# A change to a kernel

A Trainium2 kernel in Tile for eight cores. Each change is traced through the code before it is run; then its result is given, and at the end why.

## The reference

~~~python
import numpy as np
import jax
import jax.numpy as jnp
def _softmax(x, axis=-1):
    return jax.nn.softmax(x, axis=axis)
def _gelu(x):
    return jax.nn.gelu(x, approximate=True)
def _silu(x):
    return jax.nn.silu(x)
def _sigmoid(x):
    return jax.nn.sigmoid(x)
def _layernorm(x, axis=-1, eps=1e-5):
    m = jnp.mean(x, axis=axis, keepdims=True)
    v = jnp.var(x, axis=axis, keepdims=True)
    return (x - m) / jnp.sqrt(v + eps)
def _scatter_add(tgt, idx, src, axis=0):
    return tgt.at[idx].add(src)
def _segment_sum(src, seg, n):
    return jax.ops.segment_sum(src, seg, n)
kernel_name = 'mk_adj_resnorm_d2_adj_128_c4e846'
def setup_float32(seed: int = 0):
    np.random.seed(seed)
    _w = jnp.asarray
    def _rec_inputs():
        import jax
        import jax.numpy as jnp
        _gk = jax.random.key(0)
        x = -0.0003929 + 0.9999 * jax.random.normal(jax.random.fold_in(_gk, 1), (16, 1024, 128), jnp.float32)
        _a = jax.random.bernoulli(jax.random.fold_in(_gk, 2), 0.015625, (1024, 1024))
        _a = jnp.logical_or(_a, jnp.swapaxes(_a, -1, -2))
        _a = jnp.logical_or(_a, jnp.eye(1024, dtype=bool))
        _af = _a.astype(jnp.float32)
        _af = _af * jax.random.uniform(jax.random.fold_in(_gk, 3), (1024, 1024), jnp.float32, 0.05, 0.00012207)
        adj = _af
        return x, adj
    x, adj = _rec_inputs()
    def _L0_gnn_setup():
        import jax, jax.numpy as jnp
        import numpy as np
        key = jax.random.key(0)
        k1, k2, k3, k4 = jax.random.split(key, 4)
        B, N, F_in, F_out = (16, 8192, 128, 128)
        x = jax.random.normal(k1, (B, N, F_in), dtype=jnp.float32)
        adj = jax.random.uniform(k2, (N, N), dtype=jnp.float32) / N
        stdv = 1.0 / np.sqrt(F_in)
        weight = jax.random.uniform(k3, (F_in, F_out), dtype=jnp.float32, minval=-stdv, maxval=stdv)
        bias = jax.random.uniform(k4, (F_out,), dtype=jnp.float32, minval=-stdv, maxval=stdv)
        return {'x': x, 'adj': adj, 'weight': weight, 'bias': bias}
    _L0_gnn_all = _L0_gnn_setup()
    _L0_gnn_in = {k: v for k, v in _L0_gnn_all.items() if k in ('weight', 'bias', )}
    del _L0_gnn_all
    def _L1_gnn_setup():
        import jax, jax.numpy as jnp
        import numpy as np
        B, N, D = (32, 1024, 128)
        TIME_STEP = 5
        key = jax.random.key(0)
        ks = jax.random.split(key, 12)
        s2 = 1.0 / np.sqrt(2 * D)
        s1 = 1.0 / np.sqrt(D)
        return {'input': jax.random.normal(ks[0], (B, N, D), jnp.float32), 'in_matrix': jax.random.uniform(ks[1], (N, N), jnp.float32), 'out_matrix': jax.random.uniform(ks[2], (N, N), jnp.float32), 'w3_w': jax.random.normal(ks[3], (D, 2 * D), jnp.float32) * s2, 'w3_b': jnp.zeros((D,), jnp.float32), 'u3_w': jax.random.normal(ks[4], (D, D), jnp.float32) * s1, 'u3_b': jnp.zeros((D,), jnp.float32), 'w4_w': jax.random.normal(ks[5], (D, 2 * D), jnp.float32) * s2, 'w4_b': jnp.zeros((D,), jnp.float32), 'w5_w': jax.random.normal(ks[6], (D, 2 * D), jnp.float32) * s2, 'w5_b': jnp.zeros((D,), jnp.float32), 'u5_w': jax.random.normal(ks[7], (D, D), jnp.float32) * s1, 'u5_b': jnp.zeros((D,), jnp.float32), 'time_step': TIME_STEP}
    _L1_gnn_all = _L1_gnn_setup()
    _L1_gnn_in = {k: v for k, v in _L1_gnn_all.items() if k in ('w3_w', 'w3_b', 'u3_w', 'u3_b', 'w4_w', 'w4_b', 'w5_w', 'w5_b', 'u5_w', 'u5_b', )}
    del _L1_gnn_all
    return {
        "x": x,
        "adj": adj,
        "L0_gnn_weight": _L0_gnn_in["weight"],
        "L0_gnn_bias": _L0_gnn_in["bias"],
        "L1_gnn_w3_w": _L1_gnn_in["w3_w"],
        "L1_gnn_w3_b": _L1_gnn_in["w3_b"],
        "L1_gnn_u3_w": _L1_gnn_in["u3_w"],
        "L1_gnn_u3_b": _L1_gnn_in["u3_b"],
        "L1_gnn_w4_w": _L1_gnn_in["w4_w"],
        "L1_gnn_w4_b": _L1_gnn_in["w4_b"],
        "L1_gnn_w5_w": _L1_gnn_in["w5_w"],
        "L1_gnn_w5_b": _L1_gnn_in["w5_b"],
        "L1_gnn_u5_w": _L1_gnn_in["u5_w"],
        "L1_gnn_u5_b": _L1_gnn_in["u5_b"],
    }
def reference_float32(x, adj, L0_gnn_weight, L0_gnn_bias, L1_gnn_w3_w, L1_gnn_w3_b, L1_gnn_u3_w, L1_gnn_u3_b, L1_gnn_w4_w, L1_gnn_w4_b, L1_gnn_w5_w, L1_gnn_w5_b, L1_gnn_u5_w, L1_gnn_u5_b):
    import jax
    import jax.numpy as jnp
    def _L0_gnn_ref(x, adj, weight, bias):
        import jax, jax.numpy as jnp
        import numpy as np
        support = jnp.einsum('bnf,fo->bno', x, weight)
        output = jnp.einsum('nm,bmo->bno', adj, support)
        return output + bias
    def _L1_gnn_ref(input, in_matrix, out_matrix, w3_w, w3_b, u3_w, u3_b, w4_w, w4_b, w5_w, w5_b, u5_w, u5_b, time_step):
        import jax, jax.numpy as jnp
        import numpy as np
        B, N, D = (32, 1024, 128)
        TIME_STEP = 5
        def step(h, _):
            m_in = jnp.einsum('nm,bmd->bnd', in_matrix, h)
            m_out = jnp.einsum('nm,bmd->bnd', out_matrix, h)
            av = jnp.concatenate([m_in, m_out], axis=-1)
            u3 = h @ u3_w.T + u3_b
            z = jax.nn.sigmoid(av @ w3_w.T + w3_b + u3)
            r = jax.nn.sigmoid(av @ w4_w.T + w4_b + u3)
            hv = jnp.tanh(av @ w5_w.T + w5_b + (r * h @ u5_w.T + u5_b))
            h = (1.0 - z) * h + z * hv
            return (h, None)
        h, _ = jax.lax.scan(step, input, None, length=time_step)
        return h
    x = _layernorm(x + _L0_gnn_ref(x, adj, L0_gnn_weight, L0_gnn_bias), axis=-1)
    x = _layernorm(x + _L1_gnn_ref(x, adj, adj, L1_gnn_w3_w, L1_gnn_w3_b, L1_gnn_u3_w, L1_gnn_u3_b, L1_gnn_w4_w, L1_gnn_w4_b, L1_gnn_w5_w, L1_gnn_w5_b, L1_gnn_u5_w, L1_gnn_u5_b, 5), axis=-1)
    return x
def setup_inputs():
    return {k: jnp.asarray(v).astype(jnp.bfloat16) for k, v in setup_float32(0).items()}
def reference(**inputs):
    out = reference_float32(**{k: v.astype(jnp.float32) for k, v in inputs.items()})
    return jax.tree.map(lambda v: v.astype(jnp.bfloat16), out)
~~~

## The kernel

This version passes the check below.

~~~python
import concourse.bass as bass
from concourse import mybir
from concourse.kernels.custom_comms.operand import get_peer_info
from concourse.libnrt import PhysicalAddress, logical_to_physical_core_id
from concourse.masks import make_identity
BF16 = mybir.dt.bfloat16
F32 = mybir.dt.float32
ACTF = mybir.ActivationFunctionType
ALU = mybir.AluOpType
ET = mybir.EngineType
N = 1024
D = 128
KB = 8
STEPS = 5
EPS = 1e-5
def rank_address(arm, rank):
    logical = arm.logical - arm.logical % 8 + rank
    return PhysicalAddress.from_phys(logical_to_physical_core_id(logical, arm.node_id_4), node_id=arm.node_id_4)
def input_shard_spec():
    return {"x": (("core_a", "core_b", "hbm"), None, None)}
def kernel(tc, ins, outs):
    nc = tc.nc
    out = outs[0]
    x = ins["x"]
    with (
        tc.sbuf_pool(name="const", bufs=1) as const,
        tc.sbuf_pool(name="work", bufs=2) as work,
        tc.sbuf_pool(name="state", bufs=1) as state,
        tc.psum_pool(name="pbig", bufs=3) as pbig,
        tc.psum_pool(name="prz", bufs=2) as prz,
        tc.psum_pool(name="phv", bufs=2) as phv,
        tc.psum_pool(name="ptr", bufs=1) as ptr,
    ):
        adjT = [const.tile([128, KB, 512], BF16, name=f"adjT{j}") for j in range(2)]
        xs = [const.tile([128, KB, D], BF16, name=f"x{b}") for b in range(2)]
        def load_adj(i):
            nc.sync.dma_start_transpose(out=adjT[i // 2][:, :, (i % 2) * 256 : (i % 2 + 1) * 256], in_=ins["adj"][i * 256 : (i + 1) * 256, :])
        w0 = const.tile([128, D], BF16, name="w0")
        brow = const.tile([1, D], BF16, name="brow")
        wsb = {}
        for k in ("w3_w", "w4_w", "w5_w", "u3_w", "u5_w"):
            wsb[k] = const.tile([128, 256 if k[0] == "w" else 128], BF16, name=k)
        load_adj(0)
        nc.sync.dma_start(out=xs[0][:], in_=x[0].rearrange("(k p) d -> p k d", p=128))
        load_adj(1)
        nc.scalar.dma_start(out=w0[:], in_=ins["L0_gnn_weight"][:, :])
        nc.scalar.dma_start(out=brow[:], in_=ins["L0_gnn_bias"].rearrange("(o d) -> o d", o=1))
        load_adj(2)
        nc.sync.dma_start(out=xs[1][:], in_=x[1].rearrange("(k p) d -> p k d", p=128))
        load_adj(3)
        for k in ("w3_w", "w4_w", "w5_w", "u3_w", "u5_w"):
            nc.sync.dma_start(out=wsb[k][:], in_=ins["L1_gnn_" + k][:, :])
        bcol = {}
        for k in ("w3_b", "w4_b", "w5_b", "u3_b", "u5_b"):
            t = const.tile([128, 1], BF16, name=k)
            nc.sync.dma_start(out=t[:], in_=ins["L1_gnn_" + k].rearrange("(p o) -> p o", o=1))
            bcol[k] = t
        ident = const.tile([128, 128], BF16, name="ident")
        make_identity(nc, ident[:])
        nident = const.tile([128, 128], BF16, name="nident")
        nc.vector.tensor_scalar(nident[:], ident[:], -1.0, None, op0=ALU.mult)
        ones = const.tile([1, 128], BF16, name="ones")
        nc.vector.memset(ones[:], 1.0)
        brow4 = const.tile([1, 4, D], BF16, name="brow4")
        for i in range(4):
            nc.vector.tensor_copy(brow4[:, i, :], brow[:])
        eps = const.tile([128, 1], F32, name="eps")
        nc.vector.memset(eps[:], EPS)
        neghalf = const.tile([128, 8], F32, name="neghalf")
        nc.vector.memset(neghalf[:], -0.5)
        center = const.tile([128, 128], BF16, name="center")
        nc.vector.tensor_scalar(center[:], ident[:], 1.0 / D, None, op0=ALU.subtract)
        bz = const.tile([128, 1], F32, name="bz")
        nc.gpsimd.tensor_add(bz[:], bcol["w3_b"][:], bcol["u3_b"][:])
        br = const.tile([128, 1], F32, name="br")
        nc.gpsimd.tensor_add(br[:], bcol["w4_b"][:], bcol["u3_b"][:])
        bh = const.tile([128, 1], F32, name="bh")
        nc.gpsimd.tensor_add(bh[:], bcol["w5_b"][:], bcol["u5_b"][:])
        wT = const.tile([128, 5, 128], BF16, name="wT")
        def prep_weights():
            pw = prz.tile([128, 512], F32, name="rz")
            pw2 = prz.tile([128, 512], F32, name="rz")
            def grp(dst, terms):
                for i, (ap, rhs) in enumerate(terms):
                    nc.tensor.matmul(dst, lhsT=ap, rhs=rhs[:], start=(i == 0), stop=(i == len(terms) - 1))
            w3, w4, w5 = wsb["w3_w"], wsb["w4_w"], wsb["w5_w"]
            grp(pw[:, 0:128], [(w4[:, 0:128], ident), (w4[:, 128:256], ident)])
            grp(pw[:, 128:256], [(w3[:, 0:128], ident), (w3[:, 128:256], ident), (w4[:, 0:128], nident), (w4[:, 128:256], nident)])
            grp(pw[:, 256:384], [(w5[:, 0:128], ident), (w5[:, 128:256], ident)])
            grp(pw2[:, 0:128], [(wsb["u3_w"][:], ident)])
            grp(pw2[:, 128:256], [(wsb["u5_w"][:], ident)])
            nc.scalar.activation(wT[:, 0:3, :], pw[:, 0:384].rearrange("p (a d) -> p a d", a=3), ACTF.Copy)
            nc.scalar.activation(wT[:, 3:5, :], pw2[:, 0:256].rearrange("p (a d) -> p a d", a=2), ACTF.Copy)
        W4T, WDT, W5T, U3T, U5T = [wT[:, i, :] for i in range(5)]
        hN0 = [state.tile([128, KB, D], BF16, name=f"hN0_{b}") for b in range(2)]
        hN = [[state.tile([128, KB, D], BF16, name=f"hN_{b}_{i}") for i in range(2)] for b in range(2)]
        hT0 = [[state.tile([128, 512], BF16, name=f"hT0_{b}_{j}") for j in range(2)] for b in range(2)]
        curN = [hN0[0], hN0[1]]
        curT = [[hT0[b][j] for j in range(2)] for b in range(2)]
        def mm_adj(ps, src, j, ks):
            for k in ks:
                nc.tensor.matmul(ps[:], lhsT=src[:, k, :], rhs=adjT[j][:, k, :], start=(k == 0), stop=(k == KB - 1))
        def centred_norm(ps, dst, n):
            st = work.tile([128, 2, 6], F32, name="st2")
            ag = work.tile([128, 4, 2], F32, name="ag2")
            rs = work.tile([128, 4], F32, name="rs2")
            sq = work.tile([128, 128], BF16, name="sq")
            h = n // 2
            for i in range(h):
                nc.scalar.activation(sq[:], ps[:, i, :], ACTF.Square, scale=D**-0.5, accum_out=ag[:, i, 1:2])
            for i in range(h, n):
                nc.vector.bn_stats(st[:, i - h, :], ps[:, i, :])
            for i in range(h, n):
                nc.vector.bn_aggr(ag[:, i, :], st[:, i - h, :])
            nc.gpsimd.tensor_scalar(rs[:, :n], ag[:, :n, 1], EPS, None, op0=ALU.add)
            nc.gpsimd.tensor_tensor(rs[:, :n], rs[:, :n], neghalf[:, :n], op=ALU.pow)
            for i in range(h):
                nc.scalar.activation(dst[:, i, :], ps[:, i, :], ACTF.Copy, scale=rs[:, i : i + 1])
            nc.vector.tensor_mul(dst[:, h:n, :], ps[:, h:n, :], rs[:, h:n].unsqueeze(2).broadcast_to([128, n - h, 128]))
        wz = const.tile([128, 512], BF16, name="wz")
        nc.vector.memset(wz[:], 0.0)
        def warm(n):
            pw = phv.tile([128, 512], F32, name="hv")
            for _ in range(n):
                nc.tensor.matmul(pw[:], lhsT=wz[:, :128], rhs=wz[:], start=True, stop=True)
        L = {}
        def s1(b, j, h):
            if h == 0:
                py = pbig.tile([128, 512], F32, name="big")
                L[b, j] = dict(py=py, yT=work.tile([128, 512], BF16, name="yT"))
            py, yT = L[b, j]["py"], L[b, j]["yT"]
            sl = slice(256 * h, 256 * h + 256)
            for k in range(KB):
                nc.tensor.matmul(py[:, sl], lhsT=xs[b][:, k, :], rhs=adjT[j][:, k, sl], start=(k == 0), stop=(k == KB - 1))
        def ycopy(b, j):
            py, yT = L[b, j]["py"], L[b, j]["yT"]
            for h in range(2):
                sl = slice(256 * h, 256 * h + 256)
                nc.scalar.activation(yT[:, sl], py[:, sl], ACTF.Copy)
        def s2a(b, j):
            ps = prz.tile([128, 4, 128], F32, name="rz") if b == 0 else phv.tile([128, 4, 128], F32, name="hv")
            L[b, j]["ps"] = ps
            nc.tensor.matmul(ps[:], lhsT=ident[:], rhs=xs[b][:, 4 * j : 4 * j + 4, :], start=True, stop=False)
        def s2b(b, j):
            ps, yT = L[b, j]["ps"], L[b, j]["yT"]
            for i in range(4):
                nc.tensor.matmul(ps[:, i, :], lhsT=yT[:, i * 128 : (i + 1) * 128], rhs=w0[:], start=False, stop=False, skip_group_check=True)
            nc.tensor.matmul(ps[:], lhsT=ones[:], rhs=brow4[:], start=False, stop=True)
        def stats(b, j):
            ps = L[b, j]["ps"]
            st = work.tile([128, 4, 6], F32, name="st")
            ag = work.tile([128, 4, 2], F32, name="ag")
            rs = work.tile([128, 4], F32, name="rs")
            for i in reversed(range(4)):
                nc.vector.bn_stats(st[:, i, :], ps[:, i, :])
            for i in reversed(range(4)):
                nc.vector.bn_aggr(ag[:, i, :], st[:, i, :])
            if (b, j) == (1, 1):
                nc.gpsimd.tensor_scalar(rs[:], ag[:, :, 1], EPS, None, op0=ALU.add)
                nc.gpsimd.tensor_tensor(rs[:], rs[:], neghalf[:, :4], op=ALU.pow)
            else:
                nc.scalar.activation(rs[:], ag[:, :, 1], ACTF.Sqrt, bias=eps[:])
            L[b, j].update(ag=ag, rs=rs)
        def norm(b, j):
            ps, ag, rs = L[b, j]["ps"], L[b, j]["ag"], L[b, j]["rs"]
            nb = work.tile([128, 4], F32, name="nb")
            if (b, j) != (1, 1):
                nc.vector.reciprocal(rs[:], rs[:])
            nc.vector.scalar_tensor_tensor(nb[:], ag[:, :, 0], -1.0, rs[:], op0=ALU.mult, op1=ALU.mult)
            for i in range(4):
                dst = hN0[b][:, 4 * j + i, :]
                if i < 2:
                    nc.scalar.activation(dst, ps[:, i, :], ACTF.Identity, bias=nb[:, i : i + 1], scale=rs[:, i : i + 1])
                else:
                    nc.vector.tensor_scalar(dst, ps[:, i, :], rs[:, i : i + 1], nb[:, i : i + 1], op0=ALU.mult, op1=ALU.add)
        def s3(b, j):
            pt = ptr.tile([128, 512], BF16, name="tr")
            for i in range(4):
                nc.tensor.transpose(pt[:, i * 128 : (i + 1) * 128], hN0[b][:, 4 * j + i, :], ident[:])
            nc.vector.tensor_copy(hT0[b][j][:], pt[:])
        mT = [[None, None], [None, None]]
        padj = [[None, None], [None, None]]
        def adj_part(b, j, half, ks=None):
            ks = ks or range(4 * half, 4 * half + 4)
            if ks[0] == 0:
                padj[b][j] = pbig.tile([128, 512], F32, name="big")
            mm_adj(padj[b][j], curN[b], j, ks)
            if ks[-1] == KB - 1:
                mT[b][j] = work.tile([128, 512], BF16, name=f"mT{j}")
                if j == 0:
                    nc.scalar.activation(mT[b][j][:], padj[b][j][:], ACTF.Copy)
                else:
                    nc.vector.tensor_copy(mT[b][j][:], padj[b][j][:])
        G = {}
        def g1(b, j, lo=0, w=512):
            prz_t = prz.tile([128, 512], F32, name="rz")
            sl = slice(lo, lo + w)
            nc.tensor.matmul(prz_t[:, :w], lhsT=U3T, rhs=curT[b][j][:, sl], start=True, stop=False)
            nc.tensor.matmul(prz_t[:, :w], lhsT=W4T, rhs=mT[b][j][:, sl], start=False, stop=True)
            r = work.tile([128, 512], BF16, name=f"r{j}")
            nc.scalar.activation(r[:, :w], prz_t[:, :w], ACTF.Sigmoid, bias=br[:])
            G[b, j, lo] = dict(rz=prz_t, r=r)
        def g2(b, j, lo=0, w=512):
            g = G[b, j, lo]
            sl = slice(lo, lo + w)
            nc.tensor.matmul(g["rz"][:, :w], lhsT=WDT, rhs=mT[b][j][:, sl], start=False, stop=True, skip_group_check=True)
            z = work.tile([128, 512], BF16, name=f"z{j}")
            rh = work.tile([128, 512], BF16, name=f"rh{j}")
            nc.vector.tensor_mul(rh[:, :w], g["r"][:, :w], curT[b][j][:, sl])
            nc.scalar.activation(z[:, :w], g["rz"][:, :w], ACTF.Sigmoid, bias=bz[:])
            hv = phv.tile([128, 512], F32, name="hv")
            nc.tensor.matmul(hv[:, :w], lhsT=W5T, rhs=mT[b][j][:, sl], start=True, stop=False)
            g.update(z=z, rh=rh, hv=hv)
        def g3(b, j, lo=0, w=512):
            g = G[b, j, lo]
            sl = slice(lo, lo + w)
            nc.tensor.matmul(g["hv"][:, :w], lhsT=U5T, rhs=g["rh"][:, :w], start=False, stop=True)
            hvs = work.tile([128, 512], BF16, name=f"hvs{j}")
            nc.scalar.activation(hvs[:, :w], g["hv"][:, :w], ACTF.Tanh, bias=bh[:])
            d = work.tile([128, 512], BF16, name=f"d{j}")
            nc.vector.tensor_sub(d[:, :w], hvs[:, :w], curT[b][j][:, sl])
            nc.vector.tensor_mul(d[:, :w], g["z"][:, :w], d[:, :w])
            hn = work.tile([128, 512], BF16, name=f"hT_{b}_{j}")
            nc.vector.tensor_add(hn[:, :w], curT[b][j][:, sl], d[:, :w])
            g["hn"] = hn
        def g4(b, j, t):
            g = G[b, j, 0]
            pt = ptr.tile([128, 4, 128], BF16, name="tr")
            for i in range(4):
                nc.tensor.transpose(pt[:, i, :], g["hn"][:, i * 128 : (i + 1) * 128], ident[:])
            nc.vector.tensor_copy(hN[b][t % 2][:, 4 * j : 4 * j + 4, :], pt[:])
            curT[b][j] = g["hn"]
        chunks = []
        def ln2(b, j, lo=0, w=512):
            hn = G[b, j, lo]["hn"]
            nb = w // 128
            ps = pbig.tile([128, 4, 128], F32, name="big")
            for i in range(nb):
                nc.tensor.matmul(ps[:, i, :], lhsT=hn[:, i:w:nb], rhs=center[:], start=True, stop=False)
                nc.tensor.matmul(ps[:, i, :], lhsT=hT0[b][j][:, lo + i : lo + w : nb], rhs=center[:], start=False, stop=True)
            fin = state.tile([128, nb, D], BF16, name=f"fin{b}_{j}_{lo}")
            centred_norm(ps, fin, nb)
            c = len(chunks)
            every = everys[c]
            chunks.append(c)
            rows = slice(512 * j + lo, 512 * j + lo + w)
            src = fin[:].rearrange("p k d -> p (k d)")
            for arm in tc.SwitchCoreId([ET.Pool, ET.SP]):
                r = arm.logical % 8
                root = rank_address(arm, 0)
                if r != 0:
                    to = get_peer_info(arm.pa, root)
                    tcc.remote_dma(every[:, r - 1, :], src, remote_sem=tcc.sems[c], pid=to.peer_pid, routing_id=to.peer_routing_id, dma_engine_mask=to.peer_dma_mask)
                else:
                    total = sum(get_peer_info(rank_address(arm, q), root).peer_dma_mask.bit_count() for q in range(1, 8))
                    nc.sync.dma_start(out=out[b, rows, :].rearrange("(p k) d -> p (k d)", p=128), in_=src)
                    tcc.wait_entry_barrier(synchronizes=[])
                    tcc.wait_inc(tcc.sems[c], total, acquire=[every[:]])
                    o = out.rearrange("(r b) n d -> b r n d", b=2)[b, 1:8, rows, :]
                    nc.sync.dma_start(out=o.rearrange("r (p k) d -> p r (k d)", p=128), in_=every[:])
        plan = [(0, 0, 0, 512), (0, 1, 0, 512), (1, 0, 0, 512), (1, 1, 0, 256), (1, 1, 256, 256)]
        everys = [state.tile([128, 7, p[3]], BF16, name=f"every{c}") for c, p in enumerate(plan)]
        with tc.collective(replica_groups=[list(range(8))], shared_outs=[e[:] for e in everys], sems=5) as tcc:
            with tc.manual_schedule(engines={ET.PE}):
                with tc.manual_schedule(engines={ET.Activation, ET.DVE}):
                    scr = const.tile([128, 1], F32, name="scr")
                    nc.scalar.activation(scr[:], eps[:], ACTF.Sqrt)
                    warm(11)
                    s1(0, 0, 0)
                    s1(0, 0, 1)
                    ycopy(0, 0)
                    s2a(0, 0)
                    s2b(0, 0)
                    stats(0, 0)
                    s1(0, 1, 0)
                    s1(1, 0, 0)
                    s1(1, 0, 1)
                    norm(0, 0)
                    ycopy(1, 0)
                    s2a(1, 0)
                    s1(0, 1, 1)
                    s2b(1, 0)
                    stats(1, 0)
                    ycopy(0, 1)
                    s2a(0, 1)
                    s3(0, 0)
                    s1(1, 1, 0)
                    s2b(0, 1)
                    s1(1, 1, 1)
                    norm(1, 0)
                    stats(0, 1)
                    ycopy(1, 1)
                    s2a(1, 1)
                    s3(1, 0)
                    adj_part(0, 0, 0)
                    s2b(1, 1)
                    norm(0, 1)
                    nc.scalar.activation(scr[:], eps[:], ACTF.Sigmoid)
                    stats(1, 1)
                    adj_part(0, 1, 0)
                    prep_weights()
                    s3(0, 1)
                    adj_part(0, 0, 1)
                    adj_part(0, 1, 1)
                    norm(1, 1)
                pend = None
                for ph in range(2 * STEPS - 2):
                    t, Y = ph // 2, ph % 2
                    X = 1 - Y
                    g1(Y, 0)
                    adj_part(X, 0, 0)
                    g2(Y, 0)
                    g1(Y, 1)
                    adj_part(X, 1, 0)
                    if pend:
                        g4(*pend)
                        curN[pend[0]] = hN[pend[0]][pend[2] % 2]
                    g3(Y, 0)
                    g2(Y, 1)
                    if ph == 0:
                        s3(1, 1)
                    adj_part(X, 0, 1)
                    g3(Y, 1)
                    adj_part(X, 1, 1, range(4, 6))
                    g4(Y, 0, t)
                    curN[Y] = hN[Y][t % 2]
                    adj_part(X, 1, 1, range(6, 8))
                    pend = (Y, 1, t)
            g1(0, 0)
            adj_part(1, 0, 0)
            g2(0, 0)
            g1(0, 1)
            g4(*pend)
            g3(0, 0)
            adj_part(1, 0, 1)
            g2(0, 1)
            adj_part(1, 1, 0)
            ln2(0, 0)
            g3(0, 1)
            g1(1, 0)
            adj_part(1, 1, 1)
            g2(1, 0)
            ln2(0, 1)
            g1(1, 1, 0, 256)
            g3(1, 0)
            g2(1, 1, 0, 256)
            g1(1, 1, 256, 256)
            g3(1, 1, 0, 256)
            g2(1, 1, 256, 256)
            ln2(1, 0)
            g3(1, 1, 256, 256)
            ln2(1, 1, 0, 256)
            ln2(1, 1, 256, 256)
~~~

## The check

Each version is built for the chip and then run in the instruction-level simulator with its race detector on. The run must end, and the outputs must be finite and agree with the reference within bounds. A version can fail by a data race, a semaphore race, a deadlock, NaN or inf, wrong values, a read of memory that it has not written, or a refusal by the build. The simulator fills memory that was never written with NaN and refuses most reads of bytes that still belong to an earlier tile. Tile gives a tile its slot at its first write; tiles of one tag take their slots in the order in which the code first writes them, while other ready work may be reordered; a deadlock over slots is found when the kernel is built. The race detector takes semaphore waits and drains, with what follows from them, as order. Queue order serves between TensorE's matmuls and transposes, except in the row-tile case below; on another engine it does not order a compute instruction's write after an earlier compute instruction's read, whatever the distance. It also counts as data races, when nothing orders them, two engines on one PSUM bank and 32-partition quadrant, reads included; two matmuls from different row tiles of one tiling mode into one bank and quadrant; and two Pool instructions in which different Q7 cores both read or both write the same 16 partitions, the cores being counted from each operand's start partition. A wait on an engine's compute instruction covers its earlier compute instructions. Most reads of SBUF or PSUM bytes last written under another tensor's name are refused, padding included.

## Change 1, to the kernel above

~~~diff
--- before.py
+++ after.py
@@ -100,23 +100,6 @@
         def mm_adj(ps, src, j, ks):
             for k in ks:
                 nc.tensor.matmul(ps[:], lhsT=src[:, k, :], rhs=adjT[j][:, k, :], start=(k == 0), stop=(k == KB - 1))
-        def centred_norm(ps, dst, n):
-            st = work.tile([128, 2, 6], F32, name="st2")
-            ag = work.tile([128, 4, 2], F32, name="ag2")
-            rs = work.tile([128, 4], F32, name="rs2")
-            sq = work.tile([128, 128], BF16, name="sq")
-            h = n // 2
-            for i in range(h):
-                nc.scalar.activation(sq[:], ps[:, i, :], ACTF.Square, scale=D**-0.5, accum_out=ag[:, i, 1:2])
-            for i in range(h, n):
-                nc.vector.bn_stats(st[:, i - h, :], ps[:, i, :])
-            for i in range(h, n):
-                nc.vector.bn_aggr(ag[:, i, :], st[:, i - h, :])
-            nc.gpsimd.tensor_scalar(rs[:, :n], ag[:, :n, 1], EPS, None, op0=ALU.add)
-            nc.gpsimd.tensor_tensor(rs[:, :n], rs[:, :n], neghalf[:, :n], op=ALU.pow)
-            for i in range(h):
-                nc.scalar.activation(dst[:, i, :], ps[:, i, :], ACTF.Copy, scale=rs[:, i : i + 1])
-            nc.vector.tensor_mul(dst[:, h:n, :], ps[:, h:n, :], rs[:, h:n].unsqueeze(2).broadcast_to([128, n - h, 128]))
         wz = const.tile([128, 512], BF16, name="wz")
         nc.vector.memset(wz[:], 0.0)
         def warm(n):
@@ -230,37 +213,169 @@
                 nc.tensor.transpose(pt[:, i, :], g["hn"][:, i * 128 : (i + 1) * 128], ident[:])
             nc.vector.tensor_copy(hN[b][t % 2][:, 4 * j : 4 * j + 4, :], pt[:])
             curT[b][j] = g["hn"]
-        chunks = []
-        def ln2(b, j, lo=0, w=512):
-            hn = G[b, j, lo]["hn"]
-            nb = w // 128
-            ps = pbig.tile([128, 4, 128], F32, name="big")
-            for i in range(nb):
-                nc.tensor.matmul(ps[:, i, :], lhsT=hn[:, i:w:nb], rhs=center[:], start=True, stop=False)
-                nc.tensor.matmul(ps[:, i, :], lhsT=hT0[b][j][:, lo + i : lo + w : nb], rhs=center[:], start=False, stop=True)
-            fin = state.tile([128, nb, D], BF16, name=f"fin{b}_{j}_{lo}")
-            centred_norm(ps, fin, nb)
-            c = len(chunks)
+        everys = [state.tile([128, 8, 256], BF16, name=f"every{c}") for c in range(8)]
+        E = {}
+        def tail_adj(p, b, j, lo, w, half):
+            if half == 0:
+                E[p + "pb"] = pbig.tile([128, 512], F32, name="big")
+            for k in range(4 * half, 4 * half + 4):
+                nc.tensor.matmul(E[p + "pb"][:, :w], lhsT=curN[b][:, k, :], rhs=adjT[j][:, k, lo : lo + w], start=(k == 0), stop=(k == KB - 1))
+        def tail_copy(p, b, j, lo, w, eng):
+            if w == 512 or (b, j, w) not in E:
+                E[(b, j, w)] = mT[b][j] = work.tile([128, 512], BF16, name=f"mT{j}")
+            dst, src = mT[b][j][:, lo : lo + w], E[p + "pb"][:, :w]
+            if eng == "A":
+                nc.scalar.activation(dst, src, ACTF.Copy)
+            else:
+                nc.vector.tensor_copy(dst, src)
+        def tail_gate(p, b, j, lo, w, what, t):
+            last = t == STEPS - 1
+            sl = slice(lo, lo + w)
+            def sb(n):
+                return state.tile([128, w], BF16, name=p + n) if last else work.tile([128, 512], BF16, name=f"{n}{j}")
+            if what in ("g1", "w5") and p + "h" not in E:
+                E[p + "h"], E[p + "m"] = curT[b][j], mT[b][j]
+            if what == "g1":
+                E[p + "rz"] = prz.tile([128, 512], F32, name="rz")
+            h, m = E[p + "h"][:, sl], E[p + "m"][:, sl]
+            if what == "g1":
+                nc.tensor.matmul(E[p + "rz"][:, :w], lhsT=U3T, rhs=h, start=True, stop=False)
+                nc.tensor.matmul(E[p + "rz"][:, :w], lhsT=W4T, rhs=m, start=False, stop=True)
+            elif what == "ra":
+                E[p + "r"] = sb("r")
+                nc.scalar.activation(E[p + "r"][:], E[p + "rz"][:, :w], ACTF.Sigmoid, bias=br[:])
+            elif what == "wd":
+                nc.tensor.matmul(E[p + "rz"][:, :w], lhsT=WDT, rhs=m, start=False, stop=True, skip_group_check=True)
+            elif what == "za":
+                E[p + "z"] = sb("z")
+                nc.scalar.activation(E[p + "z"][:], E[p + "rz"][:, :w], ACTF.Sigmoid, bias=bz[:])
+            elif what == "rh":
+                E[p + "rh"] = sb("rh")
+                nc.vector.tensor_mul(E[p + "rh"][:], E[p + "r"][:], h)
+            elif what == "w5":
+                E[p + "hv"] = phv.tile([128, 512], F32, name="hv")
+                nc.tensor.matmul(E[p + "hv"][:, :w], lhsT=W5T, rhs=m, start=True, stop=False)
+            elif what == "u5":
+                nc.tensor.matmul(E[p + "hv"][:, :w], lhsT=U5T, rhs=E[p + "rh"][:], start=False, stop=True)
+            elif what == "ta":
+                E[p + "hvs"] = sb("hvs")
+                nc.scalar.activation(E[p + "hvs"][:], E[p + "hv"][:, :w], ACTF.Tanh, bias=bh[:])
+            elif what == "ds":
+                E[p + "d"] = sb("d")
+                nc.vector.tensor_sub(E[p + "d"][:], E[p + "hvs"][:], h)
+            elif what == "dm":
+                nc.vector.tensor_mul(E[p + "d"][:], E[p + "z"][:], E[p + "d"][:])
+            elif what == "da":
+                hn = work.tile([128, 512], BF16, name=f"hT_{b}_{j}")
+                nc.vector.tensor_add(hn[:], h, E[p + "d"][:])
+                curT[b][j] = hn
+        def tail_turn(p, b, j, t, what):
+            if what == "tp":
+                E[p + "tr"] = ptr.tile([128, 4, 128], BF16, name="tr")
+                for i in range(4):
+                    nc.tensor.transpose(E[p + "tr"][:, i, :], curT[b][j][:, i * 128 : (i + 1) * 128], ident[:])
+            else:
+                nc.vector.tensor_copy(hN[b][t % 2][:, 4 * j : 4 * j + 4, :], E[p + "tr"][:])
+                curN[b] = hN[b][t % 2]
+        def tail_norm(c, g, b, j, lo, off, what):
+            p = f"N{c}_"
             every = everys[c]
-            chunks.append(c)
-            rows = slice(512 * j + lo, 512 * j + lo + w)
-            src = fin[:].rearrange("p k d -> p (k d)")
-            for arm in tc.SwitchCoreId([ET.Pool, ET.SP]):
-                r = arm.logical % 8
-                root = rank_address(arm, 0)
-                if r != 0:
-                    to = get_peer_info(arm.pa, root)
-                    tcc.remote_dma(every[:, r - 1, :], src, remote_sem=tcc.sems[c], pid=to.peer_pid, routing_id=to.peer_routing_id, dma_engine_mask=to.peer_dma_mask)
+            src = every[:, 0, :]
+            if what == "mm":
+                ps = E[p + "ps"] = pbig.tile([128, 4, 128], F32, name="big") if c in BIG else ptr.tile([128, 4, 128], F32, name="tr")
+                terms = [(curT[b][j], lo), (hT0[b][j], lo), (E[g + "d"], off)]
+                for i in range(2):
+                    for n, (t, o) in enumerate(terms):
+                        nc.tensor.matmul(ps[:, i, :], lhsT=t[:, o + i : o + 256 : 2], rhs=center[:], start=(n == 0), stop=(n == 2))
+                E[p + "ag"] = state.tile([128, 2, 2], F32, name=p + "ag")
+                E[p + "rs"] = state.tile([128, 2], F32, name=p + "rs")
+                return
+            ps, ag, rs = E[p + "ps"], E[p + "ag"], E[p + "rs"]
+            if what == "sq":
+                sq = work.tile([128, 128], BF16, name="sq")
+                nc.scalar.activation(sq[:], ps[:, 0, :], ACTF.Square, scale=D**-0.5, accum_out=ag[:, 0, 1:2])
+            elif what == "bn":
+                E[p + "st"] = state.tile([128, 6], F32, name=p + "st")
+                nc.vector.bn_stats(E[p + "st"][:], ps[:, 1, :])
+            elif what == "ag":
+                nc.vector.bn_aggr(ag[:, 1, :], E[p + "st"][:])
+            elif what == "pa":
+                if c < POOL_NORMS:
+                    nc.gpsimd.tensor_scalar(rs[:], ag[:, :, 1], EPS, None, op0=ALU.add)
                 else:
-                    total = sum(get_peer_info(rank_address(arm, q), root).peer_dma_mask.bit_count() for q in range(1, 8))
-                    nc.sync.dma_start(out=out[b, rows, :].rearrange("(p k) d -> p (k d)", p=128), in_=src)
-                    tcc.wait_entry_barrier(synchronizes=[])
-                    tcc.wait_inc(tcc.sems[c], total, acquire=[every[:]])
-                    o = out.rearrange("(r b) n d -> b r n d", b=2)[b, 1:8, rows, :]
-                    nc.sync.dma_start(out=o.rearrange("r (p k) d -> p r (k d)", p=128), in_=every[:])
-        plan = [(0, 0, 0, 512), (0, 1, 0, 512), (1, 0, 0, 512), (1, 1, 0, 256), (1, 1, 256, 256)]
-        everys = [state.tile([128, 7, p[3]], BF16, name=f"every{c}") for c, p in enumerate(plan)]
-        with tc.collective(replica_groups=[list(range(8))], shared_outs=[e[:] for e in everys], sems=5) as tcc:
+                    nc.scalar.activation(rs[:], ag[:, :, 1], ACTF.Sqrt, bias=eps[:])
+            elif what == "pw":
+                if c < POOL_NORMS:
+                    nc.gpsimd.tensor_tensor(rs[:], rs[:], neghalf[:, :2], op=ALU.pow)
+                else:
+                    nc.vector.reciprocal(rs[:], rs[:])
+            elif what == "nm":
+                nc.vector.tensor_mul(src.rearrange("p (k d) -> p k d", d=D), ps[:, :2, :], rs[:].unsqueeze(2).broadcast_to([128, 2, 128]))
+            elif what == "sd":
+                rows = slice(512 * j + lo, 512 * j + lo + 256)
+                for arm in tc.SwitchCoreId([ET.Pool, ET.SP]):
+                    r = arm.logical % 8
+                    root = rank_address(arm, 0)
+                    if r != 0:
+                        to = get_peer_info(arm.pa, root)
+                        tcc.remote_dma(every[:, r, :], src, remote_sem=tcc.sems[c], pid=to.peer_pid, routing_id=to.peer_routing_id, dma_engine_mask=to.peer_dma_mask)
+                    else:
+                        total = sum(get_peer_info(rank_address(arm, q), root).peer_dma_mask.bit_count() for q in range(1, 8))
+                        tcc.wait_entry_barrier(synchronizes=[])
+                        tcc.wait_inc(tcc.sems[c], total, acquire=[every[:, 1:, :]])
+                        o = out.rearrange("(r b) n d -> b r n d", b=2)[b, :, rows, :]
+                        nc.sync.dma_start(out=o.rearrange("r (p k) d -> p r (k d)", p=128), in_=every[:])
+        GATES = {
+            "A0": (0, 0, 0, 512, 3), "A1": (0, 1, 0, 512, 3), "B0": (1, 0, 0, 512, 3), "B1": (1, 1, 0, 512, 3),
+            "LA0": (0, 0, 0, 512, 4), "LA1": (0, 1, 0, 512, 4), "LB0": (1, 0, 0, 512, 4),
+            "LB10": (1, 1, 0, 256, 4), "LB11": (1, 1, 256, 256, 4),
+        }
+        PRODUCTS = {
+            "Bj0": (1, 0, 0, 512), "Bj1": (1, 1, 0, 512), "Aj0": (0, 0, 0, 512), "Aj1": (0, 1, 0, 512),
+            "LBj0": (1, 0, 0, 512), "LBj10": (1, 1, 0, 256), "LBj11": (1, 1, 256, 256),
+        }
+        NORMS = [
+            ("LA0_", 0, 0, 0, 0), ("LA0_", 0, 0, 256, 256), ("LA1_", 0, 1, 0, 0), ("LA1_", 0, 1, 256, 256),
+            ("LB0_", 1, 0, 0, 0), ("LB0_", 1, 0, 256, 256), ("LB10_", 1, 1, 0, 0), ("LB11_", 1, 1, 256, 0),
+        ]
+        BIG = (1, 4, 5, 6, 7)
+        POOL_NORMS = 6
+        def tail_op(name, eng, pend):
+            p, what = name.rsplit("_", 1) if "_" in name else ("", name)
+            if what == "tbl":
+                nc.scalar.activation(scr[:], eps[:], ACTF.Sqrt)
+            elif p == "B1p":
+                tail_turn(p, pend[0], pend[1], pend[2], what)
+            elif p[0] == "N":
+                tail_norm(int(p[1:]), *NORMS[int(p[1:])], what)
+            elif p in PRODUCTS:
+                b, j, lo, w = PRODUCTS[p]
+                if what == "mc":
+                    tail_copy(p + "_", b, j, lo, w, eng)
+                else:
+                    tail_adj(p + "_", b, j, lo, w, int(what[1]))
+            elif what in ("tp", "tc"):
+                b, j, lo, w, t = GATES[p]
+                tail_turn(p + "_", b, j, t, what)
+            else:
+                b, j, lo, w, t = GATES[p]
+                tail_gate(p + "_", b, j, lo, w, what, t)
+        TAIL = """
+            A0_g1:P A0_w5:P A0_ra:A A1_w5:P Bj0_a0:P A0_rh:V A0_u5:P B1p_tp:P A0_ta:A A0_wd:P B1p_tc:V A1_g1:P A0_za:A A0_ds:V Bj1_a0:P A1_ra:A
+            A0_dm:V A0_da:V Bj0_a1:P A1_rh:V A1_u5:P Bj0_mc:A A0_tp:P A1_wd:P A1_ta:A A0_tc:V Bj1_a1:P A1_za:A A1_ds:V Aj0_a0:P Bj1_mc:V A1_dm:V
+            B0_g1:P A1_da:V B1_g1:P B0_ra:A A1_tp:P B1_ra:A B0_w5:P A1_tc:V B0_wd:P B0_rh:V Aj1_a0:P B0_za:A B1_rh:V B0_u5:P B1_w5:P B0_ta:A Aj0_a1:P
+            B0_ds:V B1_u5:P B0_dm:V Aj0_mc:A B1_wd:P Aj1_a1:P B0_da:V B1_ta:A B1_za:A B1_ds:V LA0_g1:P Aj1_mc:V LA0_w5:P LA0_ra:A B1_dm:V B0_tp:P
+            LA1_g1:P B0_tc:V LA0_rh:V LA0_wd:P LBj0_a0:P B1_da:V LA0_za:A LA1_ra:A LA0_u5:P B1_tp:P LA1_rh:V LA0_ta:A LA1_w5:P B1_tc:V LA1_wd:P
+            LA1_u5:P LA0_ds:V LA1_za:A LBj0_a1:P LA0_dm:V LA1_ta:A N0_mm:P LA1_ds:V LBj0_mc:A N1_mm:P N0_bn:V N0_sq:A LB0_g1:P N0_ag:V N1_bn:V N1_sq:A
+            N0_pa:G N1_ag:V LB0_w5:P LA1_dm:V N0_pw:G LB0_ra:A LBj10_a0:P N1_pa:G LBj11_a0:P N0_nm:V N1_pw:G LB0_rh:V N2_mm:P N0_sd:G LB0_u5:P N2_bn:V
+            N2_sq:A LB0_wd:P LB0_ta:A N2_ag:V LBj10_a1:P N1_nm:V N2_pa:G N2_pw:G LB0_za:A LBj11_a1:P LB0_ds:V LBj10_mc:A N1_sd:G N2_nm:V LB10_g1:P
+            LB0_dm:V N2_sd:G N3_mm:P LBj11_mc:V LB10_ra:A N4_mm:P N3_bn:V N3_sq:A LB11_g1:P N3_ag:V LB10_rh:V N4_sq:A N5_mm:P N3_pa:G N4_bn:V
+            LB11_ra:A N3_pw:G N4_ag:V LB11_w5:P LB11_rh:V N5_sq:A LB11_wd:P N5_bn:V LB10_wd:P N4_pa:G N3_nm:V LB11_u5:P N4_pw:G LB10_za:A LB10_w5:P
+            N5_ag:V LB10_u5:P LB11_ta:A N3_sd:G N4_nm:V LB10_ta:A LB11_ds:V LB11_za:A N4_sd:G LB10_ds:V N5_pa:G tbl:A LB11_dm:V N5_pw:G LB10_dm:V
+            N7_mm:P N5_nm:V N6_mm:P N7_sq:A N7_bn:V N5_sd:G N6_bn:V N6_sq:A N6_ag:V N7_ag:V N6_pa:A N7_pa:A N6_pw:V N6_nm:V N7_pw:V N6_sd:G N7_nm:V
+            N7_sd:G
+        """.split()
+        with tc.collective(replica_groups=[list(range(8))], shared_outs=[e[:] for e in everys], sems=8) as tcc:
             with tc.manual_schedule(engines={ET.PE}):
                 with tc.manual_schedule(engines={ET.Activation, ET.DVE}):
                     scr = const.tile([128, 1], F32, name="scr")
@@ -304,7 +419,7 @@
                     adj_part(0, 1, 1)
                     norm(1, 1)
                 pend = None
-                for ph in range(2 * STEPS - 2):
+                for ph in range(2 * STEPS - 4):
                     t, Y = ph // 2, ph % 2
                     X = 1 - Y
                     g1(Y, 0)
@@ -326,28 +441,7 @@
                     curN[Y] = hN[Y][t % 2]
                     adj_part(X, 1, 1, range(6, 8))
                     pend = (Y, 1, t)
-            g1(0, 0)
-            adj_part(1, 0, 0)
-            g2(0, 0)
-            g1(0, 1)
-            g4(*pend)
-            g3(0, 0)
-            adj_part(1, 0, 1)
-            g2(0, 1)
-            adj_part(1, 1, 0)
-            ln2(0, 0)
-            g3(0, 1)
-            g1(1, 0)
-            adj_part(1, 1, 1)
-            g2(1, 0)
-            ln2(0, 1)
-            g1(1, 1, 0, 256)
-            g3(1, 0)
-            g2(1, 1, 0, 256)
-            g1(1, 1, 256, 256)
-            g3(1, 1, 0, 256)
-            g2(1, 1, 256, 256)
-            ln2(1, 0)
-            g3(1, 1, 256, 256)
-            ln2(1, 1, 0, 256)
-            ln2(1, 1, 256, 256)
+            with tc.manual_schedule(engines={ET.PE, ET.Activation, ET.DVE, ET.Pool}):
+                for op in TAIL:
+                    name, eng = op.split(":")
+                    tail_op(name, eng, pend)
~~~

### Trace

1. The diff, hunk by hunk:
 - `centred_norm` is removed.
 - `ln2` and its five-chunk plan go. In come eight `everys` of [128, 8, 256] and the helpers `tail_adj`, `tail_copy`, `tail_gate`, `tail_turn`, `tail_norm` and `tail_op`, driven by the `TAIL` list. Tags touched include "big", "rz", "hv", "tr", "mT*" and "hT_*", plus new state tiles.
 - `sems=5` becomes 8.
 - The main loop shrinks from 8 phases to 6.
 - The old tail is replaced by the `TAIL` walk, in fixed order on PE, Activation, DVE and Pool.

2. PSUM tag "rz", two slots. First writes: A0, A1, B0, B1, LA0, LA1, LB0, LB10, LB11. `B0_g1` needs A0's bank; `A0_za` stands before it. `LA1_g1` needs B1's; `B1_za` comes just before `LA0_g1`. `LB11_g1` needs LB0's; `LB0_za` is earlier. Every `wd` follows its `ra` and precedes its `za`, so sigmoid r reads before the WD terms are added. Closed.

3. Tag "hv", two slots: A0, A1, B0, B1, LA0, LA1, LB0, LB11, LB10. `B0_w5` needs `A0_ta`, `LA0_w5` needs `B0_ta`, `LB11_w5` needs `LA1_ta`, `LB10_w5` needs `LB0_ta`. All are listed earlier.

4. Tag "tr", one slot: B1p, A0, A1, B0, B1, then N0, N2, N3. Each `tc` precedes the next `tp`; `N0_nm` precedes `N2_mm`, and `N2_nm` precedes `N3_mm`. An fp32 [128, 4, 128] tile is 2 KiB, one bank. Tag "big", three slots: N1, LBj10 and LBj11 are live together; `N1_nm` and `LBj10_mc` precede `N4_mm`, and `N4_nm` precedes `N7_mm`, where N5, N7 and N6 make three. No cycle.

5. `every[:, 0, :]` is now the local result and `every[:, r, :]` the arrival area. On rank 0, DVE writes slot 0 in `nm`, and remote writes land in slots 1 to 7, covered by `acquire=[every[:, 1:, :]]`. The store reads both; the slot-0 write is an ordinary tracked dependency. Each chunk has its own semaphore of the eight. Output rows: `(p k)` with k = 2 matches the lhsT stride `o + i : o + 256 : 2`. These indices agree.

6. Operand legality: Pool's `pa` and `pw` touch only SBUF tiles `ag`, `rs` and `neghalf`. `nm` has one PSUM input plus an SBUF broadcast. `ag[:, 0, 1]` is written by the Square accumulator and `ag[:, 1, 1]` by `bn_aggr`, so both columns read by `pa` are written. No fault there.

7. The final norm sums `curT`, `hT0` and `d` through `center`. For LA0, `curT[0][0]` is the state after `A0_da` and `d` the last update, so their sum is the final h. LB10 and LB11 use offset 0 into their own 256-wide `d`, with `lo` 0 and 256 into the wide tiles. Correct algebra.

8. The hand-over from loop to tail. Last trip ph = 5: t = 2, Y = 1, X = 0. On entry `pend` = (0, 1, 2), so `g4(*pend)` sets `curT[0][1]`. Then `g4(Y, 0, t)` sets `curT[1][0]`. `g3(1, 1)` stores its result only as `g["hn"] = hn`. The trip ends with `pend = (Y, 1, t)` = (1, 1, 2), and no `g4` runs on it: the removed tail held `g4(*pend)`.

9. Question: does `B1p` do what that `g4` did? `g4` transposed `g["hn"]`, then ran `curT[b][j] = g["hn"]`. The new path is `tail_turn(p, pend[0], pend[1], pend[2], what)`, whose `tp` transposes `curT[b][j][:, i * 128 : (i + 1) * 128]`. For (1, 1), `curT[1][1]` was last assigned in ph = 4, by `g4(1, 1, 1)`. It holds the t = 1 state. Nothing in the loop or tail assigns the t = 2 `hn` before `B1p_tp`; `da` for B1 comes far later. So the transposed block is one time step old.

10. Consequences by hand. `B1p_tc` puts the t = 1 half into `hN[1][0][:, 4:8, :]`, so `Bj0_a1` and `Bj1_a1` multiply a stale half of the nodes. `B1_g1` captures `E["B1_h"] = curT[1][1]`, also stale, and `B1_rh`, `B1_ds` and `B1_da` use it. Batch 1, nodes 512 to 1023, thus loses one of five GRU updates outright, and batch 1's other nodes receive neighbours one step old. The t = 2 `hn` is never read.

11. Could that be a slot cycle instead? Tag `hT_1_1` has two slots: t = 1's tile and t = 2's. `B1_da` first writes a third tile while reading t = 1's. The t = 2 tile has no reader after its add, so its slot is released, and slots come from a free pool. The new tile can take it. A strict rotation would make the instruction wait on its own operand; the printed lines do not show rotation.

12. Does the stale block read unwritten or foreign bytes? The t = 1 tile is still held by its later readers, so its data is intact and finite. No NaN and no refused read.

13. Could the size hide under the bounds? One update moves h by z·(hv − h), with z around one half and the state of order one after layernorm. Skipping one of five for a quarter of each core's rows changes values by a sizeable fraction in an output normalised to order one. bf16 rounding is far smaller.

14. Weighing: slots, banks, semaphores and the send path close. The stale `curT[1][1]` in `B1p_tp` and `B1_g1` is certain on every schedule, since it is a Python binding made at trace time. The race detector has nothing to flag in these reads of `curT[1][1]`, for they are tracked. The forecast is finite, wrong values in batch 1; a build-time slot cycle over `hT_1_1` is a weaker second.

Verdict before the run: it gives wrong values (chance of passing: 5 in 100).

### Result

The version gave wrong values.

~~~text
AssertionError: relative error 3.444496e-02 > 2e-2
assert 0.03444495648340242 < 0.02
~~~

## Trying a fix

Step 9 found it: `B1p_tp` and `B1_g1` read the old `curT[1][1]`. The message's 3.444496e-02 against 2e-2 is finite wrong values, as that gives. A repair can bind the last pending `hn` before the walk; one place serves both readers, and the other three entries are current.

~~~diff
--- before.py
+++ after.py
@@ -443,4 +443,5 @@
                     pend = (Y, 1, t)
             with tc.manual_schedule(engines={ET.PE, ET.Activation, ET.DVE, ET.Pool}):
+                curT[pend[0]][pend[1]] = G[pend[0], pend[1], 0]["hn"]
                 for op in TAIL:
                     name, eng = op.split(":")
~~~

`B1p_tp` transposes the t = 2 state, and `B1_g1` captures it as `B1_h`, so all five updates reach batch 1. No tile or instruction is added. Tag `hT_1_1` still has two slots: `B1_da` takes the one of t = 1, whose readers lie in the loop, while t = 2 stays live. The remaining risk is a second fault, in the eight norms or the sends, hidden behind the same error figure; the indices and slots show none. Chance of passing: 91 in 100.

The patched version passed the check.

The run confirms that binding the last pending `hn` before the walk brings the outputs within bounds; the patched version was not run on a chip. The patch cures the fault, adds no instruction and gives up nothing of the change. By the code, the same binding beside `pend = (Y, 1, t)` would serve too (not run). One reference in the try's cause is short: step 9 names only `B1p_tp`; `B1_g1` stands in step 10.

## Why change 1 failed

An operand is whatever tile a Python name holds when the instruction is traced; this comes from the code, where `g3` only stores its result and a later line binds `curT`. Before the change, the old tail's `g4(*pend)` both transposed that result and bound it, before any gate of the tail read it. The wrong tile is built into the program, so a chip would compute the same wrong state (not run).

The trace in hindsight. Steps 8 and 9 decided it, and both hold. The count in step 13 holds too: 512 of 2048 rows per core are "a quarter".

The size in step 13 rests on a guess: "z around one half" and "a sizeable fraction" come from no printed line, and the overall error was about 1.7 times the bound.

The result settles the doubt of step 11: the build found no slot cycle over `hT_1_1`. The patched version does not have that doubt, since `B1_da` there reads the t = 2 tile and the t = 1 tile has no reader left.

To carry over. When the epilogue of a software-pipelined loop is rewritten, list each Python binding that the removed epilogue call made, and check which time step each name holds when the new code first reads it.
